# A change to a kernel

A Trainium2 kernel in raw Bass. Each change is traced through the code before it is run; then its result is given, and at the end why.

## The inputs

The reference program's inputs, by name, type and shape:

~~~text
x: float32 [6250, 256]
src: int32 [106250]
dst: int32 [106250]
L0_gnn_w0_w: float32 [256, 256]
L0_gnn_w0_b: float32 [256]
L0_gnn_w1_w: float32 [128, 256]
L0_gnn_w1_b: float32 [128]
L0_ffn_W1: float32 [256, 1024]
L0_ffn_b1: float32 [1024]
L0_ffn_Wg: float32 [1024, 8]
L0_ffn_bg: float32 [8]
L0_ffn_Wd: float32 [8, 1024, 256]
L0_ffn_bd: float32 [8, 256]
~~~

## The kernel

This version passes the check below. Parts that the changes do not touch are left out, as marked.

~~~python
import concourse.bass as bass
from concourse import mybir
from contextlib import ExitStack
P = 128
D = 256
DN = 128
HID = 1024
EXPERTS = 8
NODES = 6250
EDGES = 106250
EPS = 1e-5
TILES = 52
GT = 4
GROUPS = TILES // GT
GN = GT * P
# ... lines 16 to 37 stand in the diff
NOWHERE = 1 << 16
class Steps:
    def __init__(self, eng, sem):
        self.eng, self.sem, self.base, self.n = eng, sem, 0, 0
    def at(self, base):
        self.base, self.n = base, 0
    def done(self, ins):
        ins.then_inc(self.sem, 1)
        self.n += 1
        return ins
    def wait(self):
        self.eng.wait_ge(self.sem, self.base + self.n)
def build(nc, x, src_cols, dst_cols, dst_chunks, w01, b01, W1, b1, Wg, bg, Wd, bd, out):
    f32, f16, bf16, i32 = (mybir.dt.float32, mybir.dt.float16, mybir.dt.bfloat16, mybir.dt.int32)
    ALU, ACT, AX = mybir.AluOpType, mybir.ActivationFunctionType, mybir.AxisListType
    ds = bass.ds
    with ExitStack() as whole:
        def allocators(ctx):
            return (lambda n, s, d: ctx.enter_context(nc.sbuf_tensor(n, s, d)),
                    lambda n, s, d: ctx.enter_context(nc.psum_tensor(n, s, d)),
                    lambda n: ctx.enter_context(nc.semaphore(n)))
        sb, _, sem = allocators(whole)
# ... lines 60 to 64 left out
        sumT = sb("sumT", [P, TILES * P], f32)
        ident_f = sb("ident_f", [P, P], f32)
        ident_h = sb("ident_h", [P, P], f16)
        with ExitStack() as front:
            sbf, _, _ = allocators(front)
            v1p = sbf("v1p", [P, PARTS, TILES, DN], bf16)
            prepare(nc, allocators, x, w01, b01, residual, v1p, ident_f, ident_h,
                    f32, f16, bf16, i32, ALU, ACT, AX, ds)
            graph(nc, allocators, src_cols, dst_cols, dst_chunks, span_lo, span_hi, chunk_min, chunk_max, v1p, sumT, ident_h,
                  f32, f16, bf16, i32, ALU, ACT, AX, ds)
        ffn(nc, allocators, residual, sumT, ident_f, W1, b1, Wg, bg, Wd, bd, out,
            f32, f16, bf16, i32, ALU, ACT, AX, ds)
def flat2(ap):
    return ap.rearrange("p a d -> p (a d)")
def prepare(nc, allocators, x, w01, b01, residual, v1p, ident_f, ident_h,
            f32, f16, bf16, i32, ALU, ACT, AX, ds):
    with ExitStack() as ctx:
        sb, pb, sem = allocators(ctx)
        X = sb("X", [P, TILES, D], f32)
        XN = sb("XN", [P, GT, D], f32)
        Y = sb("Y", [P, GT, D], f32)
        W = sb("W", [P, 2, D + DN], f32)
# ... lines 87 to 91 left out
        xT = sb("xT", [P, 2, GN], f32)
        v1 = sb("v1", [P, GT, DN], f32)
        rest = sb("rest", [P, GT, DN], f32)
        tps = pb("tps", [P, 2, GN], f32)
        vps = pb("vps", [P, GT, 512], f32)
# ... lines 97 to 101 left out
        v1_used, res_ok, res_out, dve_own, pool_own = (sem("v1_used"), sem("res_ok"), sem("res_out"),
                                                       sem("dve_own"), sem("pool_own"))
        vps_free, dve_turn, act_turn, pool_turn = sem("vps_free"), sem("dve_turn"), sem("act_turn"), sem("pool_turn")
# ... lines 105 to 108 left out
        def _(sp):
# ... lines 110 to 112 left out
            with sp.Fori(1, GROUPS) as g:
                sp.wait_ge(x_in, g * 16)
                sp.dma_start(X[:, ds(g * GT, GT), :], x_t[:, ds(g * GT, GT), :]).then_inc(x_in, 16)
            with sp.Fori(0, GROUPS) as g:
                sp.wait_ge(res_ok, g + 1)
                sp.dma_start(res_t[:, ds(g * GT, GT), :], X[:, ds(g * GT, GT), :]).then_inc(res_out, 16)
            sp.wait_ge(res_out, GROUPS * 16)
        @block.gpsimd
        def _(pool):
# ... lines 122 to 127 left out
            pool.tensor_copy(ident_h[:, :], ident_f[:, :]).then_inc(consts, 1)
            with pool.Fori(0, GROUPS) as g:
                pool.wait_ge(hi_ok, g + 1)
                pool.sem_inc(pool_turn, 1)
                pool.tensor_tensor(rest[:, :, :], v1[:, :, :], v1p[:, 0, ds(g * GT, GT), :],
                                   ALU.subtract).then_inc(rest_ok, 1)
                pool.wait_ge(mid_ok, g + 1)
                pool.sem_inc(pool_turn, 1)
                pool.tensor_tensor(v1p[:, 2, ds(g * GT, GT), :], rest[:, :, :], v1p[:, 1, ds(g * GT, GT), :],
                                   ALU.subtract).then_inc(v1_used, 1)
        @block.vector
        def _(dve):
            with dve.Fori(0, GROUPS) as g:
# ... lines 141 to 151 left out
            def normalise(g):
                for u in range(GT):
                    last = nc.vector.tensor_scalar(XN[:, u, :], flat2(X[:, ds(g * GT + u, 1), :]),
                                                   flat2(moments[:, ds(g * GT + u, 1), 0:1]), rstd[:, ds(g * GT + u, 1)],
                                                   ALU.subtract, ALU.mult)
                last.then_inc(xn_ok, 1)
            def finish(g):
                dve.wait_ge(vps_ok, g + 1)
                for u in range(GT):
                    nc.vector.tensor_tensor(Y[:, u, :], vps[:, u, 0:D], bias[:, 0:D], ALU.add).then_inc(dve_own, 1)
                dve.wait_ge(v1_used, g + 1)
                for u in range(GT):
                    last = nc.vector.tensor_tensor(v1[:, u, :], vps[:, u, D:D + DN], bias[:, D:D + DN], ALU.add)
                last.then_inc(v1_ok, 1)
# ... lines 166 to 168 left out
                nc.vector.tensor_tensor(X[:, ds(g * GT, GT), :], X[:, ds(g * GT, GT), :], Y[:, :, :],
                                        ALU.add).then_inc(res_ok, 1)
                dve.wait_ge(res_ok, g + 1)
            normalise(0)
            with dve.Fori(0, GROUPS - 1) as g:
# ... lines 174 to 177 left out
            finish(GROUPS - 1)
        @block.scalar
        def _(act):
# ... lines 181 to 184 left out
            with act.Fori(0, GROUPS) as g:
                act.wait_ge(tps_ok, g + 1)
                nc.scalar.copy(xT[:, :, :], tps[:, :, :]).then_inc(xT_ok, 1)
                act.wait_ge(v1_ok, g + 1)
                act.sem_inc(act_turn, 1)
                nc.scalar.copy(v1p[:, 0, ds(g * GT, GT), :], v1[:, :, :]).then_inc(hi_ok, 1)
                act.wait_ge(rest_ok, g + 1)
                act.sem_inc(act_turn, 1)
                nc.scalar.copy(v1p[:, 1, ds(g * GT, GT), :], rest[:, :, :]).then_inc(mid_ok, 1)
        @block.tensor
        def _(pe):
# ... lines 196 to 198 left out
            with pe.Fori(0, GROUPS) as g:
                pe.wait_ge(xn_ok, g + 1)
                for u in range(GT):
                    for k in range(2):
                        last = nc.tensor.transpose(tps[:, k, u * P:(u + 1) * P],
                                                   XN[:, u, k * P:(k + 1) * P],
                                                   ident_f[:, :])
                last.then_inc(tps_ok, 1)
                pe.wait_ge(xT_ok, g + 1)
                pe.wait_ge(vps_free, g + 1)
                for u in range(GT):
                    for k in range(2):
                        last = nc.tensor.matmul(vps[:, u, 0:D + DN], xT[:, k, u * P:(u + 1) * P], W[:, k, :],
                                                start=(k == 0), stop=(k == 1))
                last.then_inc(vps_ok, 1)
def graph(nc, allocators, src_cols, dst_cols, dst_chunks, span_lo, span_hi, chunk_min, chunk_max, v1p, sumT, ident_h,
# ... lines 215 to 231 stand in the diff
        tmp_b = sb("tmp_b", [1, WINDOWS], f32)
        ranges = sb("ranges", [1, WINDOWS * 2], i32)
# ... lines 234 to 246 stand in the diff
        dst_f = take(CHUNKS_PAD, f32)
        ends = take(2 * CHUNK_TILES, f32)
        first_node = take(2 * WIN_TILES, f32)
        spans = take(2 * WIN_TILES, f32)
        edges_in, iotas, own, ends_ok, ends_out, rows_in = (sem("edges_in"), sem("iotas"), sem("own"),
                                                           sem("ends_ok"), sem("ends_out"), sem("rows_in"))
# ... lines 253 to 270 stand in the diff
            sp.dma_start(dst_by_chunk.rearrange("p (c e) -> p c e", e=P),
                         dst_chunks.rearrange("(c p) e -> p c e", p=P)).then_inc(edges_in, 16)
            sp.dma_start(dst_i, dst_cols[:, :]).then_inc(edges_in, 16)
            sp.dma_start(src_i, src_cols[:, :]).then_inc(edges_in, 16)
            sp.wait_ge(ends_ok, 1)
            with nc.allow_non_contiguous_dma(reason="a word per chunk, once"):
                sp.dma_start(chunk_min.rearrange("(c p) -> p c", p=P), ends[:, 0:CHUNK_TILES]).then_inc(ends_out, 16)
                sp.dma_start(chunk_max.rearrange("(c p) -> p c", p=P), ends[:, CHUNK_TILES:]).then_inc(ends_out, 16)
            sp.wait_ge(ends_out, 32)
            sp.dma_start(min_row, chunk_min[0:CHUNKS].rearrange("(a n) -> a n", a=1).to_broadcast([P, CHUNKS])).then_inc(rows_in, 16)
            sp.dma_start(max_row, chunk_max[0:CHUNKS].rearrange("(a n) -> a n", a=1).to_broadcast([P, CHUNKS])).then_inc(rows_in, 16)
            sp.wait_ge(spans_ok, 1)
            with nc.allow_non_contiguous_dma(reason="a word per window, once"):
                sp.dma_start(span_lo.rearrange("(c p) -> p c", p=P), spans[:, 0:WIN_TILES]).then_inc(spans_out, 16)
                sp.dma_start(span_hi.rearrange("(c p) -> p c", p=P), spans[:, WIN_TILES:]).then_inc(spans_out, 16)
            sp.wait_ge(spans_out, 32)
            sp.dma_start(lo_f[:, :], span_lo[0:WINDOWS].rearrange("(a n) -> a n", a=1)).then_inc(spans_in, 16)
            sp.dma_start(hi_f[:, :], span_hi[0:WINDOWS].rearrange("(a n) -> a n", a=1)).then_inc(spans_in, 16)
        @block.gpsimd
        def _(pool):
            pool.memset(zeros[:, :], 0.0).then_inc(zeroed, 1)
            pool.iota(iota_i, [[1, WCOL]], base=0, channel_multiplier=0).then_inc(iotas, 1)
# ... lines 293 to 314 stand in the diff
            def then(ins):
                step.done(ins)
                step.wait()
            dve.wait_ge(iotas, 4)
            dve.wait_ge(edges_in, 48)
            nc.vector.tensor_copy(iota_row[:, :], iota_i[:, 0:P])
            nc.vector.tensor_copy(iota_col[:, :], iota_i)
            nc.vector.tensor_scalar(win_row[:, :], win_i, -float(P), None, ALU.mult)
            nc.vector.tensor_scalar(win_col[:, :], win_i, -float(WIN), None, ALU.mult)
            nc.vector.tensor_scalar(first_node[:, 0:WIN_TILES], part_a[:, 0:WIN_TILES], 1.0, None, ALU.mult)
            nc.vector.tensor_scalar(first_node[:, WIN_TILES:], part_a[:, 0:WIN_TILES], float(WIN), None, ALU.add)
# ... lines 326 to 330 left out
            nc.vector.tensor_scalar(before, after, -1.0, float(CHUNKS + 1), ALU.mult, ALU.add)
            nc.vector.tensor_single_scalar(part_a, src_i, P - 1, ALU.bitwise_and)
            then(nc.vector.tensor_single_scalar(part_b, dst_i, 4, ALU.arith_shift_right))
            then(nc.vector.scalar_tensor_tensor(row_code[:, :], part_b, float(P), part_a, ALU.mult, ALU.add))
            then(nc.vector.tensor_single_scalar(part_a, src_i, 7, ALU.arith_shift_right))
            then(nc.vector.scalar_tensor_tensor(col_code[:, :], part_a, float(WIN), dst_i, ALU.mult, ALU.add))
# ... lines 337 to 343 left out
                                             op=ALU.max, axis=AX.X))
            nc.vector.tensor_scalar(spans[:, 0:WIN_TILES], spans[:, 0:WIN_TILES], -1.0, float(CHUNKS),
                                    ALU.mult, ALU.add).then_inc(spans_ok, 1)
            dve.wait_ge(spans_in, 32)
            then(nc.vector.tensor_tensor(tmp_a[:, :], hi_f[:, :], lo_f[:, :], ALU.subtract))
            then(nc.vector.tensor_reduce(out=longest[:, 0:1], in_=tmp_a[:, :], op=ALU.max, axis=AX.X))
            then(nc.vector.tensor_scalar(longest[:, 1:2], longest[:, 0:1], 1.0, None, ALU.max))
# ... lines 351 to 359 stand in the diff
                dve.wait_ge(ranges_used, r + 1)
                then(nc.vector.tensor_tensor(tmp_a[:, :], lo_f[:, :], hi_f[:, :], ALU.is_lt))
# ... lines 362 to 522 stand in the diff
    with ExitStack() as ctx:
        sb, _, _ = allocators(ctx)
        rows = nc.dram_tensor("rows", [TILES * P, 2 * D], f32, kind="Internal").ap()
        order = nc.dram_tensor("order", [SLOTS, 4], i32, kind="Internal").ap()
        w1 = sb("w1", [P, K1, HID], f32)
        b1c = sb("b1c", [P, KH], f32)
        wd = sb("wd", [P, KH, EXPERTS * D], f32)
        bdr = sb("bdr", [P, EXPERTS * D], f32)
        expert = sb("expert", [P, SLOT_TILES], i32)
        route(nc, allocators, residual, sumT, ident_f, W1, b1, Wg, bg, Wd, bd, rows, order, w1, b1c, wd, bdr, expert,
              f32, i32, ALU, ACT, AX, ds)
        experts(nc, allocators, ident_f, rows, order, w1, b1c, wd, bdr, expert, out,
                f32, i32, ALU, ACT, AX, ds)
def spread(ap, shape):
    return ap.unsqueeze(2).to_broadcast(shape)
def route(nc, allocators, residual, sumT, ident_f, W1, b1, Wg, bg, Wd, bd, rows, order, w1, b1c, wd, bdr, expert,
          f32, i32, ALU, ACT, AX, ds):
    with ExitStack() as ctx:
        sb, pb, sem = allocators(ctx)
        X = sb("rX", [P, TILES, D], f32)
        XN = sb("rXN", [P, GT, D], f32)
        nbT = sb("nbT", [P, GN], f32)
# ... lines 545 to 550 left out
        xT = sb("r_xT", [P, K1, GN], f32)
        H = sb("r_H", [P, KH, GN], f32)
        logits = sb("logits", [P, TILES, EXPERTS], f32)
        hflat = H[:, :, :].rearrange("p a b -> p (a b)")
        taken = [0]
        def take(*dims):
            n = dims[0] * (dims[1] if len(dims) > 1 else 1)
            taken[0] += n
            v = hflat[:, taken[0] - n:taken[0]]
# ... lines 560 to 566 left out
        tiles_i = take(EXPERTS).bitcast(i32)
# ... lines 568 to 572 left out
        ints = sb("ints", [P, TILES + SLOT_TILES + EXPERTS], i32)
        pos_i = sb("pos_i", [P, TILES], i32)
        entry = sb("entry", [P, TILES, 4], i32)
        blank = sb("blank", [P, SLOT_TILES, 4], i32)
        nb = pb("nb", [P, GN], f32)
        up = pb("r_up", [P, 2, 512], f32)
        tps = pb("r_tps", [P, K1, GN], f32)
        gate = pb("gate", [P, GT, EXPERTS], f32)
        before_ps = pb("before_ps", [P, 512], f32)
        total_ps = pb("total_ps", [P, 512], f32)
# ... lines 583 to 590 left out
        pe_turn, act_turn, dve_turn, pool_turn, pool_own = (sem("r_pe_turn"), sem("r_act_turn"), sem("r_dve_turn"),
# ... lines 592 to 598 left out
        def _(sp):
            sp.dma_start(X[:, 0:GT, :], res_t[:, 0:GT, :]).then_inc(x_in, 16)
            with sp.Fori(1, GROUPS) as g:
# ... lines 602 to 605 left out
            with sp.Fori(0, GROUPS) as g:
# ... lines 607 to 609 left out
            sp.wait_ge(rows_out, GROUPS * 32)
        @block.gpsimd
        def _(pool):
# ... lines 613 to 629 left out
            with pool.Fori(0, GROUPS) as g:
                pool.wait_ge(nb_free, g + 1)
                pool.sem_inc(pool_turn, 1)
                pool.tensor_copy(nbT[:, :], sumT[:, ds(g * GN, GN)]).then_inc(nb_in, 1)
# ... lines 634 to 641 left out
        def _(dve):
            step = Steps(dve, own)
            def then(ins):
                step.done(ins)
                step.wait()
            with dve.Fori(0, GROUPS) as g:
# ... lines 648 to 651 left out
                then(nc.vector.tensor_tensor(x, x, nb[:, :].rearrange("p (t n) -> p t n", n=DN), ALU.add))
                dve.sem_inc(nb_used, 1)
                for t in range(GT):
                    step.done(nc.vector.bn_stats(flat2(stats[:, ds(g * GT + t, 1), :]), flat2(X[:, ds(g * GT + t, 1), :])))
                assert step.n == 5
            step.at(GROUPS * 5)
# ... lines 658 to 663 left out
            def normalise(g):
                for u in range(GT):
                    last = nc.vector.tensor_scalar(XN[:, u, :], flat2(X[:, ds(g * GT + u, 1), :]),
                                                   flat2(mv[:, ds(g * GT + u, 1), 0:1]), rstd[:, ds(g * GT + u, 1)],
                                                   ALU.subtract, ALU.mult)
                last.then_inc(xn_ok, 1)
            def add_bias(g):
                dve.wait_ge(gate_ok, g + 1)
                dve.sem_inc(dve_turn, 1)
                nc.vector.tensor_tensor(logits[:, ds(g * GT, GT), :], gate[:, :, :],
                                        bgr[:, :].unsqueeze(1).to_broadcast([P, GT, EXPERTS]), ALU.add).then_inc(gate_used, 1)
            normalise(0)
            with dve.Fori(0, GROUPS - 1) as g:
# ... lines 677 to 681 left out
            add_bias(GROUPS - 1)
            dve.wait_ge(gate_used, GROUPS + 1)
            shape = [P, TILES, EXPERTS]
            then(nc.vector.tensor_reduce(out=top, in_=logits[:, :, :], op=ALU.max, axis=AX.X))
            nc.vector.tensor_tensor(cand, logits[:, :, :], spread(top, shape), ALU.subtract).then_inc(shift_ok, 1)
            dve.wait_ge(exp_ok, 1)
            then(nc.vector.tensor_reduce(out=top, in_=expo, op=ALU.add, axis=AX.X))
# ... lines 689 to 693 left out
            then(nc.vector.tensor_tensor(cand, prob, spread(weight, shape), ALU.is_equal))
            then(nc.vector.tensor_tensor(cand, cand, rank[:, :].unsqueeze(1).to_broadcast(shape), ALU.mult))
            then(nc.vector.tensor_reduce(out=top, in_=cand, op=ALU.max, axis=AX.X))
            step.done(nc.vector.tensor_tensor(sel, cand, spread(top, shape), ALU.is_equal))
            then(nc.vector.tensor_scalar(valid, ints[:, 0:TILES], float(NODES), None, ALU.is_lt))
            nc.vector.tensor_copy(entry[:, :, 2], weight.bitcast(i32)).then_inc(pos_ok, 1)
# ... lines 700 to 706 left out
            while far < TILES:
                step.done(nc.vector.tensor_copy(scan[b][:, 0:far, :], scan[a][:, 0:far, :]))
                then(nc.vector.tensor_tensor(scan[b][:, far:, :], scan[a][:, far:, :], scan[a][:, 0:TILES - far, :], ALU.add))
                a, b, far = b, a, 2 * far
            then(nc.vector.tensor_scalar(tiles_of, scan[a][:, TILES - 1, :], float(P - 1), None, ALU.add))
# ... lines 712 to 716 left out
            while far < EXPERTS:
                step.done(nc.vector.tensor_copy(e1[:, 0:far], e0[:, 0:far]))
                then(nc.vector.tensor_tensor(e1[:, far:], e0[:, far:], e0[:, 0:EXPERTS - far], ALU.add))
                e0, e1, far = e1, e0, 2 * far
            then(nc.vector.tensor_tensor(base, e0, tiles_of, ALU.subtract))
            then(nc.vector.tensor_scalar(base, base, float(P), None, ALU.mult))
            then(nc.vector.tensor_tensor(place, scan[a], total, ALU.subtract))
            then(nc.vector.tensor_tensor(place, place, before, ALU.add))
            then(nc.vector.tensor_tensor(place, place, base.unsqueeze(1).to_broadcast(shape), ALU.add))
            then(nc.vector.tensor_tensor(place, place, sel, ALU.mult))
            step.done(nc.vector.tensor_reduce(out=pos, in_=place, op=ALU.add, axis=AX.X))
            then(nc.vector.tensor_scalar(valid, valid, -float(NOWHERE), float(NOWHERE), ALU.mult, ALU.add))
# ... lines 729 to 736 left out
        def _(act):
# ... lines 738 to 749 left out
            with act.Fori(0, GROUPS) as g:
                act.wait_ge(tps_ok, g + 1)
                nc.scalar.copy(xT[:, :, :], tps[:, :, :]).then_inc(xT_ok, 1)
# ... lines 753 to 755 left out
            act.wait_ge(gate_ok, GROUPS)
# ... lines 757 to 760 left out
        def _(pe):
            pe.sem_inc(nb_free, 1)
            with pe.Fori(0, GROUPS) as g:
                pe.wait_ge(nb_in, g + 1)
                for t in range(GT):
                    last = nc.tensor.transpose(nb[:, t * P:(t + 1) * P], nbT[:, t * P:(t + 1) * P], ident_f[:, :])
                last.then_inc(nb_ok, 1)
# ... lines 768 to 771 left out
            def turn(g):
                pe.wait_ge(xn_ok, g + 1)
                for t in range(GT):
                    for k in range(K1):
                        last = nc.tensor.transpose(tps[:, k, t * P:(t + 1) * P], XN[:, t, k * P:(k + 1) * P], ident_f[:, :])
                last.then_inc(tps_ok, 1)
            def hidden(g):
                pe.wait_ge(xT_ok, g + 1)
                for j in range(KH):
                    pe.wait_ge(h_ok, g * KH + (j - 1 + 2))
                    for k in range(K1):
                        last = nc.tensor.matmul(up[:, j % 2, :], w1[:, k, j * P:(j + 1) * P], xT[:, k, :],
                                                start=(k == 0), stop=(k == K1 - 1))
                    last.then_inc(up_ok, 1)
            def logit(g):
                pe.wait_ge(h_ok, g * KH + (KH + 2))
                pe.wait_ge(gate_used, g + 1)
                for t in range(GT):
                    for j in range(KH):
                        last = nc.tensor.matmul(gate[:, t, :], H[:, j, t * P:(t + 1) * P], wg[:, j, :],
                                                start=(j == 0), stop=(j == KH - 1))
                last.then_inc(gate_ok, 1)
# ... lines 794 to 806 left out
def experts(nc, allocators, ident_f, rows, order, w1, b1c, wd, bdr, expert, out,
            f32, i32, ALU, ACT, AX, ds):
    with ExitStack() as ctx:
        sb, pb, sem = allocators(ctx)
        R = sb("R", [P, 2, GT, 2 * D], f32)
# ... lines 812 to 815 left out
        H = sb("e_H", [P, KH, GN], f32)
# ... lines 817 to 825 left out
        pe_turn, dve_turn, pool_turn = sem("e_pe_turn"), sem("e_dve_turn"), sem("e_pool_turn")
# ... lines 827 to 832 left out
        def _(pool):
            def gather(i, s):
# ... lines 835 to 837 left out
                pool.sem_inc(pool_turn, 1)
# ... lines 839 to 841 left out
            def scatter(i, s):
                pool.wait_ge(y_ok, i * (2 * GT) + (s + 1) * GT)
                pool.sem_inc(pool_turn, 1)
# ... lines 845 to 848 left out
            def written(i, s):
                pool.wait_ge(row_out[s], i * (16 * GT) + 16 * GT)
                pool.sem_inc(pool_turn, 1)
# ... lines 852 to 866 left out
        def _(dve):
            dve.wait_ge(who_in, 16)
            with dve.Fori(0, PAIRS_E) as i:
                for s in range(2):
                    dve.wait_ge(row_in[s], i * (16 * GT) + 16 * GT)
                    for u in range(GT):
# ... lines 873 to 877 left out
                        nc.vector.tensor_tensor(y, down[:, u % 2, 0:D], bdr[:, ds(e * D, D)], ALU.add).then_inc(down_used, 1)
                        dve.wait_ge(down_used, n + 3)
                        dve.sem_inc(dve_turn, 1)
                        nc.vector.scalar_tensor_tensor(y, y, flat2(who[:, ds(n, 1), 2:3].bitcast(f32)), R[:, s, u, 0:D],
                                                       ALU.mult, ALU.add).then_inc(y_ok, 1)
        @block.scalar
        def _(act):
            with act.Fori(0, 2 * PAIRS_E) as g:
                act.wait_ge(tps_ok, g + 1)
                nc.scalar.copy(xT[:, :, :], tps[:, :, :]).then_inc(xT_ok, 1)
# ... lines 888 to 891 left out
        def _(pe):
            def turn(i, s):
                pe.wait_ge(row_in[s], i * (16 * GT) + 16 * GT)
                for t in range(GT):
                    for k in range(K1):
                        last = nc.tensor.transpose(tps[:, k, t * P:(t + 1) * P], R[:, s, t, D + k * P:D + (k + 1) * P], ident_f[:, :])
                last.then_inc(tps_ok, 1)
            def hidden(i, s):
                g = i * 2 + s
                pe.wait_ge(xT_ok, g + 1)
                for j in range(KH):
                    pe.wait_ge(h_ok, g * KH + (j - 1 + 2))
                    for k in range(K1):
                        last = nc.tensor.matmul(up[:, j % 2, :], w1[:, k, j * P:(j + 1) * P], xT[:, k, :],
                                                start=(k == 0), stop=(k == K1 - 1))
                    last.then_inc(up_ok, 1)
            def products(i, s):
                pe.wait_ge(h_ok, (i * 2 + s) * KH + (KH + 2))
                for u in range(GT):
# ... lines 911 to 913 left out
                    pe.sem_inc(pe_turn, 1)
                    for j in range(KH):
                        last = nc.tensor.matmul(down[:, u % 2, 0:D], H[:, j, u * P:(u + 1) * P],
                                                wd[:, j, ds(e * D, D)], start=(j == 0), stop=(j == KH - 1))
                    last.then_inc(down_ok, 1)
# ... lines 919 to 961 left out
~~~

## The check

Each version is built for the chip and then run in the instruction-level simulator with its race detector on. The run must end, and the outputs must be finite and agree with the reference within bounds. A version can fail by a data race, a semaphore race, a deadlock, NaN or inf, wrong values, a read of memory that it has not written, or a refusal by the build. The simulator fills memory that was never written with NaN and refuses most reads of bytes that still belong to an earlier tile.

## Change 1, to the kernel above

~~~diff
--- before.py
+++ after.py
@@ -16,22 +16,26 @@
 SRC_TILES = 49
 SRC_PAD = 50
 WIN = 16
-WPG = GN // WIN
-WINDOWS = GROUPS * WPG
+CT = 3
+BANDS = -(-SRC_TILES // CT)
+BN = CT * P
+WPB = BN // WIN
+WINDOWS = BANDS * WPB
 WCOL = SRC_PAD * WIN
 HALF = WCOL // 2
+BT = 2
+BLOCK = BT * P
+BLOCKS = SRC_PAD // BT
 CHUNKS = -(-EDGES // P)
 CHUNK_TILES = -(-CHUNKS // P)
 CHUNKS_PAD = CHUNK_TILES * P
 WIN_TILES = -(-WINDOWS // P)
 WIN_PAD = WIN_TILES * P
 NO_NODE = 8192
-SUB = 16
-RING = 4
+UNIT = 3
+SUB = 5 * UNIT
 PARTS = 3
-PAIRS = (SRC_TILES - 1) // GT // 2
-BLOCKS = 2 * PAIRS + 1
-RESULTS = BLOCKS + 1
+assert WPB == BLOCKS - 1 and BANDS % 2 == 1 and SUB * P <= 2048
 K1, KH = D // P, HID // P
 SLOT_TILES = (NODES + EXPERTS * (P - 1)) // P
 SLOTS = SLOT_TILES * P
@@ -215,17 +219,18 @@
           f32, f16, bf16, i32, ALU, ACT, AX, ds):
     with ExitStack() as ctx:
         sb, pb, sem = allocators(ctx)
-        counts = sb("counts", [P, SRC_PAD, GN], f16)
-        countsT = sb("countsT", [P, 2, GT, GN], f16)
-        src_hot = sb("src_hot", [P, RING * P], f16)
-        pair_hot = sb("pair_hot", [P, RING * WCOL], f16)
+        counts = [sb("counts_even", [P, SRC_PAD, BN], f16), sb("counts_odd", [P, SRC_PAD, BN], f16)]
+        countsT = sb("countsT", [P, 2, CT * BLOCK], f16)
+        src_hot = sb("src_hot", [P, 2, UNIT, P], f16)
+        pair_hot = sb("pair_hot", [P, 2, UNIT, WCOL], f16)
         row_code = sb("row_code", [P, CHUNKS_PAD], f32)
         col_code = sb("col_code", [P, CHUNKS_PAD], f32)
         iota_row = sb("iota_row", [P, P], f16)
         iota_col = sb("iota_col", [P, WCOL], f16)
         win_row = sb("win_row", [P, WIN_PAD], f32)
         win_col = sb("win_col", [P, WIN_PAD], f32)
-        stage = sb("stage", [P, 2, GN], f32)
+        stage_s = sb("stage_s", [P, BLOCK], f32)
+        stage_d = sb("stage_d", [P, BN], f32)
         lo_f = sb("lo_f", [1, WINDOWS], f32)
         hi_f = sb("hi_f", [1, WINDOWS], f32)
         tmp_a = sb("tmp_a", [1, WINDOWS], f32)
@@ -234,13 +239,15 @@
         longest = sb("longest", [1, 2], f32)
         longest_i = sb("longest_i", [1, 2], i32)
         zeros = sb("zeros", [P, P], f16)
-        big = pb("big", [P, 4, 512], f32)
-        res = pb("res", [P, 2, 512], f32)
-        flat = counts[:, :, :].rearrange("p a b -> p (a b)")
-        taken = [0]
+        win_ps = [pb("win_even", [P, 2, 512], f32), pb("win_odd", [P, 2, 512], f32)]
+        turned = pb("turned", [P, 2 * 512], f32)
+        dst_ps = pb("dst_ps", [P, 512], f32)
+        src_ps = pb("src_ps", [P, 512], f32)
+        taken = {i32: 0, f32: 0}
         def take(n, dt):
-            taken[0] += n
-            return flat.bitcast(dt)[:, taken[0] - n:taken[0]]
+            taken[dt] += n
+            flat = counts[dt == f32][:, :, :].rearrange("p a b -> p (a b)")
+            return flat.bitcast(dt)[:, taken[dt] - n:taken[dt]]
         src_i, dst_i, part_a, part_b, dst_by_chunk = (take(CHUNKS_PAD, i32) for _ in range(5))
         win_i, iota_i, after_i = take(WIN_PAD, i32), take(WCOL, i32), take(CHUNKS, i32)
         min_row, max_row, after, before, found = (take(CHUNKS, f32) for _ in range(5))
@@ -253,18 +260,19 @@
         spans_ok, spans_out, spans_in = sem("spans_ok"), sem("spans_out"), sem("spans_in")
         ranges_ok, longest_ok, ranges_used = sem("ranges_ok"), sem("longest_ok"), sem("ranges_used")
         hot_ok, hot_free, win_ok, win_free = sem("hot_ok"), sem("hot_free"), sem("win_ok"), sem("win_free")
-        turned_ok, copied_a, copied_d = sem("turned_ok"), sem("copied_a"), sem("copied_d")
-        res_ok, stage_ok, stage_free, zeroed = sem("g_res_ok"), sem("stage_ok"), sem("stage_free"), sem("zeroed")
+        turned_ok, turned_free = sem("turned_ok"), sem("turned_free")
+        src_ok, src_staged, src_added = sem("src_ok"), sem("src_staged"), sem("src_added")
+        dst_ok, dst_staged, dst_added, zeroed = sem("dst_ok"), sem("dst_staged"), sem("dst_added"), sem("zeroed")
         pe_turn, act_turn, dve_turn, pool_turn = (sem("g_pe_turn"), sem("g_act_turn"), sem("g_dve_turn"),
                                                   sem("g_pool_turn"))
         block = ctx.enter_context(nc.Block())
         def passes(eng):
             eng.wait_ge(longest_ok, 1)
-            n = eng.value_load(longest_i[0:1, 0:1], min_val=1, max_val=CHUNKS + 2)
+            n = eng.value_load(longest_i[0:1, 0:1], min_val=1, max_val=CHUNKS)
             return eng.snap((n + (SUB - 1)) // SUB, min_val=1, max_val=CHUNKS // SUB + 1)
         def window_range(eng, w):
             lo = eng.value_load(ranges[0:1, ds(w * 2, 1)], min_val=0, max_val=CHUNKS)
-            hi = eng.value_load(ranges[0:1, ds(w * 2 + 1, 1)], min_val=2, max_val=CHUNKS + 2)
+            hi = eng.value_load(ranges[0:1, ds(w * 2 + 1, 1)], min_val=1, max_val=CHUNKS + SUB)
             return lo, hi
         @block.sync
         def _(sp):
@@ -293,22 +301,32 @@
             pool.iota(win_i, [[1, WIN_PAD]], base=0, channel_multiplier=0).then_inc(iotas, 1)
             pool.iota(after_i, [[1, CHUNKS]], base=1, channel_multiplier=0).then_inc(iotas, 1)
             pool.iota(part_a[:, 0:WIN_TILES], [[P * WIN, WIN_TILES]], base=0, channel_multiplier=WIN).then_inc(iotas, 1)
-            pool.memset(sumT[:, :], 0.0).then_inc(stage_free, 2)
+            pool.memset(sumT[:, :], 0.0).then_inc(src_added, 1)
+            pool.memset(stage_d[:, :], 0.0).then_inc(dst_added, 1)
             n_pass = passes(pool)
             with pool.Fori(0, n_pass) as r:
-                with pool.Fori(0, GROUPS) as g:
-                    done = pool.snap((r * GROUPS + g) * RESULTS)
-                    def add(k, node0, n, slot):
-                        pool.wait_ge(stage_ok, done + (k + 3))
-                        pool.wait_ge(stage_free, done + (k + 2))
+                with pool.Fori(0, BANDS) as g:
+                    band = pool.snap(r * BANDS + g)
+                    def add_sources(k):
+                        pool.wait_ge(src_staged, band * BLOCKS + (k + 2))
+                        pool.wait_ge(src_added, band * BLOCKS + (k + 1))
+                        pool.wait_ge(dst_added, band + 1)
                         pool.sem_inc(pool_turn, 1)
-                        pool.tensor_tensor(sumT[:, ds(node0, n)], sumT[:, ds(node0, n)], stage[:, slot, 0:n],
-                                           ALU.add).then_inc(stage_free, 1)
-                    add(0, g * GN, GN, 0)
-                    with pool.Fori(0, PAIRS) as q:
-                        for s in range(2):
-                            add(q * 2 + (s + 1), q * (2 * GN) + s * GN, GN, (s + 1) % 2)
-                    add(BLOCKS, 2 * PAIRS * GN, P, BLOCKS % 2)
+                        v = sumT[:, ds(k * BLOCK, BLOCK)]
+                        pool.tensor_tensor(v, v, stage_s[:, :], ALU.add).then_inc(src_added, 1)
+                    with pool.Fori(0, WPB) as k:
+                        add_sources(k)
+                    pool.wait_ge(dst_staged, band + 2)
+                    pool.wait_ge(src_added, band * BLOCKS + BLOCKS)
+                    pool.sem_inc(pool_turn, 1)
+                    v = sumT[:, ds(g * BN, BN)]
+                    pool.tensor_tensor(v, v, stage_d[:, :], ALU.add).then_inc(dst_added, 1)
+                    pool.wait_ge(dst_added, band + 2)
+                    pool.sem_inc(pool_turn, 1)
+                    pool.wait_ge(src_staged, band * BLOCKS + (BLOCKS + 1))
+                    pool.sem_inc(pool_turn, 1)
+                    v = sumT[:, (BLOCKS - 1) * BLOCK:BLOCKS * BLOCK]
+                    pool.tensor_tensor(v, v, stage_s[:, :], ALU.add).then_inc(src_added, 1)
         @block.vector
         def _(dve):
             step = Steps(dve, own)
@@ -351,9 +369,12 @@
             nc.vector.tensor_copy(longest_i[:, 0:1], longest[:, 1:2]).then_inc(longest_ok, 1)
             before_passes = step.n
             n_pass = passes(dve)
-            count = dve.alloc_register("hot_count")
-            slot = dve.alloc_register("hot_slot")
-            dve.reg_mov(count, 0)
+            made = dve.alloc_register("units_made")
+            need = dve.alloc_register("units_needed")
+            marks = [dve.alloc_register("units_even"), dve.alloc_register("units_odd")]
+            dve.reg_mov(made, 0)
+            for m in marks:
+                dve.reg_mov(m, 0)
             table = ranges[:, :].rearrange("p (w two) -> p w two", two=2)
             with dve.Fori(0, n_pass) as r:
                 step.at(r * 10 + before_passes)
@@ -362,161 +383,167 @@
                 then(nc.vector.tensor_scalar(tmp_b[:, :], lo_f[:, :], float(-CHUNKS), None, ALU.add))
                 then(nc.vector.tensor_tensor(tmp_b[:, :], tmp_b[:, :], tmp_a[:, :], ALU.mult))
                 then(nc.vector.tensor_scalar(table[:, :, 0], tmp_b[:, :], float(CHUNKS), None, ALU.add))
-                then(nc.vector.tensor_scalar(tmp_b[:, :], lo_f[:, :], 2.0, None, ALU.add))
+                then(nc.vector.tensor_scalar(tmp_b[:, :], lo_f[:, :], 1.0, None, ALU.add))
                 then(nc.vector.tensor_tensor(tmp_b[:, :], tmp_b[:, :], hi_f[:, :], ALU.max))
                 then(nc.vector.tensor_scalar(lo_f[:, :], lo_f[:, :], float(SUB), None, ALU.add))
                 then(nc.vector.tensor_tensor(tmp_b[:, :], tmp_b[:, :], lo_f[:, :], ALU.min))
-                then(nc.vector.tensor_scalar(tmp_b[:, :], tmp_b[:, :], float(-(CHUNKS + 2)), None, ALU.add))
+                then(nc.vector.tensor_scalar(tmp_b[:, :], tmp_b[:, :], float(-(CHUNKS + 1)), None, ALU.add))
                 then(nc.vector.tensor_tensor(tmp_b[:, :], tmp_b[:, :], tmp_a[:, :], ALU.mult))
-                nc.vector.tensor_scalar(table[:, :, 1], tmp_b[:, :], float(CHUNKS + 2), None, ALU.add).then_inc(ranges_ok, 1)
+                nc.vector.tensor_scalar(table[:, :, 1], tmp_b[:, :], float(CHUNKS + 1), None, ALU.add).then_inc(ranges_ok, 1)
                 dve.wait_ge(ranges_ok, r + 1)
                 dve.sem_inc(dve_turn, 1)
-                with dve.Fori(0, GROUPS) as g:
-                    with dve.Fori(0, WPG) as j:
-                        w = dve.snap(g * WPG + j, min_val=0, max_val=WINDOWS - 1)
+                with dve.Fori(0, WINDOWS // 2) as j:
+                    for s in range(2):
+                        w = dve.snap(j * 2 + s, min_val=0, max_val=WINDOWS - 1)
                         lo, hi = window_range(dve, w)
-                        with dve.Fori(lo, hi) as c_any:
-                            c = dve.snap(c_any, min_val=0, max_val=CHUNKS + 1)
-                            dve.reg_alu(slot, count, RING - 1, ALU.bitwise_and)
-                            s = dve.snap(slot, min_val=0, max_val=RING - 1)
-                            dve.reg_add(count, count, 1)
-                            dve.wait_ge(hot_free, dve.snap(count))
+                        dve.reg_mov(need, marks[s])
+                        with dve.Fori(lo, hi, UNIT) as c_any:
+                            c = dve.snap(c_any, min_val=0, max_val=CHUNKS + SUB)
+                            dve.wait_ge(hot_free, dve.snap(need) + 1)
                             dve.sem_inc(dve_turn, 1)
-                            nc.vector.tensor_scalar(src_hot[:, ds(s * P, P)], iota_row[:, :], row_code[:, ds(c, 1)],
-                                                    win_row[:, ds(w, 1)], ALU.subtract, ALU.is_equal).then_inc(hot_ok, 1)
-                            nc.vector.tensor_scalar(pair_hot[:, ds(s * WCOL, WCOL)], iota_col[:, :],
-                                                    col_code[:, ds(c, 1)], win_col[:, ds(w, 1)],
-                                                    ALU.subtract, ALU.is_equal).then_inc(hot_ok, 1)
-                    turned = dve.snap((r * GROUPS + g) * BLOCKS)
-                    def copy(b, s, n):
-                        dve.wait_ge(turned_ok, turned + (b + 1))
-                        nc.vector.tensor_copy(countsT[:, s, 0:2, 0:n], big[:, 0:2, 0:n]).then_inc(copied_d, 1)
-                    with dve.Fori(0, PAIRS) as q:
-                        for s in range(2):
-                            copy(q * 2 + s, s, GN)
-                    copy(2 * PAIRS, 0, P)
+                            for u in range(UNIT):
+                                nc.vector.tensor_scalar(src_hot[:, s, u, :], iota_row[:, :], row_code[:, ds(c + u, 1)],
+                                                        win_row[:, ds(w, 1)], ALU.subtract, ALU.is_equal)
+                                last = nc.vector.tensor_scalar(pair_hot[:, s, u, :], iota_col[:, :],
+                                                               col_code[:, ds(c + u, 1)], win_col[:, ds(w, 1)],
+                                                               ALU.subtract, ALU.is_equal)
+                            last.then_inc(hot_ok, 1)
+                            dve.reg_add(made, made, 1)
+                            dve.reg_mov(need, made)
+                        dve.reg_mov(marks[s], made)
         @block.scalar
         def _(act):
             act.sem_inc(win_free, 2)
+            act.sem_inc(turned_free, 1)
+            act.sem_inc(src_staged, 1)
+            act.sem_inc(dst_staged, 1)
             n_pass = passes(act)
+            def window(built, k, s, buf):
+                act.wait_ge(win_ok, built * WPB + (k + 1))
+                act.sem_inc(act_turn, 1)
+                nc.scalar.copy(counts[buf][:, :, ds(k * WIN, WIN)].rearrange("p (b h) w -> p b h w", b=2),
+                               win_ps[s][:, :, 0:HALF].rearrange("p b (h w) -> p b h w", w=WIN)).then_inc(win_free, 1)
+            def turned_copy(band, k, s):
+                act.wait_ge(turned_ok, band * BLOCKS + (k + 1))
+                nc.scalar.copy(countsT[:, s, :], turned[:, 0:CT * BLOCK]).then_inc(turned_free, 1)
+            def sources(band, k):
+                act.wait_ge(src_ok, band * BLOCKS + (k + 1))
+                act.wait_ge(src_added, band * BLOCKS + (k + 1))
+                nc.scalar.copy(stage_s[:, :], src_ps[:, 0:BLOCK]).then_inc(src_staged, 1)
+            def multiply_step(band, k, s):
+                turned_copy(band, k + 1, 1 - s)
+                sources(band, k)
+            def end_of_band(band):
+                act.wait_ge(dst_ok, band + 1)
+                act.wait_ge(dst_added, band + 1)
+                nc.scalar.copy(stage_d[:, :], dst_ps[:, 0:BN]).then_inc(dst_staged, 1)
+                sources(band, BLOCKS - 1)
             with act.Fori(0, n_pass) as r:
-                with act.Fori(0, GROUPS) as g:
-                    group = act.snap(r * GROUPS + g)
-                    with act.Fori(0, WPG // 2) as j:
-                        for s in range(2):
-                            act.wait_ge(win_ok, group * WPG + j * 2 + (s + 1))
-                            act.sem_inc(act_turn, 1)
-                            nc.scalar.copy(counts[:, :, ds(j * (2 * WIN) + s * WIN, WIN)].rearrange("p (b h) w -> p b h w", b=2),
-                                           big[:, 2 * s:2 * s + 2, 0:HALF].rearrange("p b (h w) -> p b h w", w=WIN)
-                                           ).then_inc(win_free, 1)
-                    def copy(b, s, n):
-                        act.wait_ge(turned_ok, group * BLOCKS + (b + 1))
-                        nc.scalar.copy(countsT[:, s, 2:4, 0:n], big[:, 2:4, 0:n]).then_inc(copied_a, 1)
-                    def result(k, slot, n):
-                        act.wait_ge(res_ok, group * RESULTS + (k + 1))
-                        act.wait_ge(stage_free, group * RESULTS + (k + 1))
-                        nc.scalar.copy(stage[:, slot, 0:n], res[:, slot, 0:n]).then_inc(stage_ok, 1)
-                    with act.Fori(0, PAIRS) as q:
-                        for s in range(2):
-                            copy(q * 2 + s, s, GN)
-                            result(q * 2 + s, s, GN)
-                    copy(2 * PAIRS, 0, P)
-                    result(2 * PAIRS, 0, GN)
-                    result(BLOCKS, 1, P)
+                with act.Fori(0, WPB // 2) as q:
+                    for s in range(2):
+                        window(r * BANDS, q * 2 + s, s, 0)
+                with act.Fori(0, BANDS // 2) as i:
+                    for odd in range(2):
+                        band = act.snap(r * BANDS + i * 2 + odd)
+                        turned_copy(band, 0, 0)
+                        with act.Fori(0, WPB // 2) as q:
+                            for s in range(2):
+                                window(band + 1, q * 2 + s, s, 1 - odd)
+                                multiply_step(band, q * 2 + s, s)
+                        end_of_band(band)
+                band = act.snap(r * BANDS + (BANDS - 1))
+                turned_copy(band, 0, 0)
+                with act.Fori(0, WPB // 2) as q:
+                    for s in range(2):
+                        multiply_step(band, q * 2 + s, s)
+                end_of_band(band)
         @block.tensor
         def _(pe):
             pe.wait_ge(zeroed, 1)
-            pe.sem_inc(hot_free, RING)
-            pe.sem_inc(copied_a, 1)
-            pe.sem_inc(copied_d, 1)
-            pe.sem_inc(stage_ok, 2)
+            pe.sem_inc(hot_free, 1)
             pe.sem_inc(ranges_used, 1)
             n_pass = passes(pe)
-            count = pe.alloc_register("hot_seen")
-            slot = pe.alloc_register("hot_slot_pe")
-            pe.reg_mov(count, 0)
+            seen = pe.alloc_register("units_seen")
+            pe.reg_mov(seen, 0)
+            def window(r, g, k, s):
+                w = pe.snap(g * WPB + k, min_val=0, max_val=WINDOWS - 1)
+                lo, hi = window_range(pe, w)
+                pe.wait_ge(win_free, r * WINDOWS + w + 1)
+                pe.sem_inc(pe_turn, 1)
+                for b in range(2):
+                    nc.tensor.matmul(win_ps[s][:, b, HALF:HALF + 1], zeros[:, :], zeros[:, 0:1], start=True, stop=False)
+                with pe.Fori(lo, hi, UNIT) as _c:
+                    pe.reg_add(seen, seen, 1)
+                    pe.wait_ge(hot_ok, pe.snap(seen))
+                    for u in range(UNIT):
+                        for b in range(2):
+                            last = nc.tensor.matmul(win_ps[s][:, b, 0:HALF], src_hot[:, s, u, :],
+                                                    pair_hot[:, s, u, b * HALF:(b + 1) * HALF], start=False, stop=False)
+                    last.then_inc(hot_free, 1)
+                for b in range(2):
+                    last = nc.tensor.matmul(win_ps[s][:, b, HALF:HALF + 1], zeros[:, :], zeros[:, 0:1], start=False, stop=True)
+                last.then_inc(win_ok, 1)
+            def turn(band, k, buf):
+                pe.wait_ge(turned_free, band * BLOCKS + (k + 1))
+                pe.sem_inc(pe_turn, 1)
+                for t in range(CT):
+                    for u in range(BT):
+                        last = nc.tensor.matmul(turned[:, (t * BT + u) * P:(t * BT + u + 1) * P],
+                                                flat2(counts[buf][:, ds(k * BT + u, 1), t * P:(t + 1) * P]),
+                                                ident_h[:, :], start=True, stop=True)
+                last.then_inc(turned_ok, 1)
+            def to_destinations(k, buf, first, final):
+                for u in range(BT):
+                    for part in range(PARTS):
+                        last = nc.tensor.matmul(dst_ps[:, 0:BN], flat2(v1p[:, part, ds(k * BT + u, 1), :]),
+                                                flat2(counts[buf][:, ds(k * BT + u, 1), :]),
+                                                start=(first and u == 0 and part == 0),
+                                                stop=(final and u == BT - 1 and part == PARTS - 1))
+                return last
+            def to_sources(band, g, k, s):
+                pe.wait_ge(turned_free, band * BLOCKS + (k + 2))
+                pe.wait_ge(src_staged, band * BLOCKS + (k + 1))
+                pe.sem_inc(pe_turn, 1)
+                for t in range(CT):
+                    for part in range(PARTS):
+                        last = nc.tensor.matmul(src_ps[:, 0:BLOCK], flat2(v1p[:, part, ds(g * CT + t, 1), :]),
+                                                countsT[:, s, t * BLOCK:(t + 1) * BLOCK],
+                                                start=(t == 0 and part == 0), stop=(t == CT - 1 and part == PARTS - 1))
+                last.then_inc(src_ok, 1)
+            def multiply_step(band, g, k, s, buf):
+                to_destinations(k, buf, False, False)
+                turn(band, k + 1, buf)
+                to_sources(band, g, k, s)
+            def start_of_band(band, buf):
+                pe.wait_ge(win_free, band * WPB + (WPB + 2))
+                pe.wait_ge(dst_staged, band + 1)
+                turn(band, 0, buf)
+                nc.tensor.matmul(dst_ps[:, BN:BN + 1], zeros[:, :], zeros[:, 0:1], start=True, stop=False)
+            def end_of_band(band, g, buf):
+                to_destinations(BLOCKS - 1, buf, False, True).then_inc(dst_ok, 1)
+                to_sources(band, g, BLOCKS - 1, 0)
             with pe.Fori(0, n_pass) as r:
                 pe.wait_ge(ranges_ok, r + 1)
                 pe.sem_inc(pe_turn, 1)
-                with pe.Fori(0, GROUPS) as g:
-                    group = pe.snap(r * GROUPS + g)
-                    pe.wait_ge(copied_a, group * BLOCKS + 1)
-                    pe.wait_ge(copied_d, group * BLOCKS + 1)
-                    pe.sem_inc(pe_turn, 1)
-                    with pe.Fori(0, WPG // 2) as j:
-                        for half in range(2):
-                            w = pe.snap(g * WPG + j * 2 + half, min_val=0, max_val=WINDOWS - 1)
-                            lo, hi = window_range(pe, w)
-                            pe.wait_ge(win_free, group * WPG + j * 2 + (half + 1))
-                            def item(start):
-                                pe.reg_alu(slot, count, RING - 1, ALU.bitwise_and)
-                                s = pe.snap(slot, min_val=0, max_val=RING - 1)
-                                pe.reg_add(count, count, 1)
-                                pe.wait_ge(hot_ok, pe.snap(count) * 2)
-                                pe.sem_inc(pe_turn, 1)
-                                for b in range(2):
-                                    last = nc.tensor.matmul(big[:, 2 * half + b, 0:HALF], src_hot[:, ds(s * P, P)],
-                                                            pair_hot[:, ds(s * WCOL + b * HALF, HALF)],
-                                                            start=start, stop=False)
-                                last.then_inc(hot_free, 1)
-                            item(True)
-                            with pe.Fori(lo + 1, hi) as c:
-                                item(False)
-                            for b in range(2):
-                                last = nc.tensor.matmul(big[:, 2 * half + b, 0:1], zeros[:, :], zeros[:, 0:1],
-                                                        start=False, stop=True)
-                            last.then_inc(win_ok, 1)
-                    def turn(b, n_src):
-                        for u in range(n_src):
-                            for t in range(GT):
-                                last = nc.tensor.matmul(big[:, t, u * P:(u + 1) * P],
-                                                        counts[:, ds(b * GT + u, 1), t * P:(t + 1) * P].rearrange("p a n -> p (a n)"),
-                                                        ident_h[:, :], start=True, stop=True)
-                        last.then_inc(turned_ok, 1)
-                    def to_sources(b, s, k, slot, n):
-                        pe.wait_ge(copied_a, group * BLOCKS + (b + 2))
-                        pe.wait_ge(copied_d, group * BLOCKS + (b + 2))
-                        pe.wait_ge(stage_ok, group * RESULTS + (k + 1))
-                        pe.sem_inc(pe_turn, 1)
-                        for t in range(GT):
-                            for part in range(PARTS):
-                                last = nc.tensor.matmul(res[:, slot, 0:n],
-                                                        v1p[:, part, ds(g * GT + t, 1), :].rearrange("p a n -> p (a n)"),
-                                                        countsT[:, s, t, 0:n],
-                                                        start=(t == 0 and part == 0), stop=(t == GT - 1 and part == PARTS - 1))
-                        last.then_inc(res_ok, 1)
-                    pe.wait_ge(win_free, group * WPG + (WPG + 2))
-                    pe.sem_inc(pe_turn, 1)
-                    turn(0, GT)
-                    pe.wait_ge(stage_ok, group * RESULTS + 1)
-                    pe.sem_inc(pe_turn, 1)
-                    def to_destinations(h, first, final):
-                        for part in range(PARTS):
-                            last = nc.tensor.matmul(res[:, 0, :], v1p[:, part, ds(h, 1), :].rearrange("p a n -> p (a n)"),
-                                                    counts[:, ds(h, 1), :].rearrange("p a n -> p (a n)"),
-                                                    start=(first and part == 0), stop=(final and part == PARTS - 1))
-                        return last
-                    to_destinations(0, True, False)
-                    with pe.Fori(0, (SRC_TILES - 1) // GT - 1) as q:
-                        for u in range(GT):
-                            to_destinations(q * GT + (u + 1), False, False)
-                    for u in range(GT):
-                        last = to_destinations(SRC_TILES - GT + u, False, u == GT - 1)
-                    last.then_inc(res_ok, 1)
-                    def turn_next(b, n_src):
-                        pe.wait_ge(copied_a, group * BLOCKS + (b + 1))
-                        pe.wait_ge(copied_d, group * BLOCKS + (b + 1))
-                        pe.sem_inc(pe_turn, 1)
-                        turn(b, n_src)
-                    with pe.Fori(0, PAIRS - 1) as q:
-                        for s in range(2):
-                            turn_next(q * 2 + (s + 1), GT)
-                            to_sources(q * 2 + s, s, q * 2 + (s + 1), (s + 1) % 2, GN)
-                    turn_next(2 * PAIRS - 1, GT)
-                    to_sources(2 * PAIRS - 2, 0, 2 * PAIRS - 1, 1, GN)
-                    turn_next(2 * PAIRS, 1)
-                    to_sources(2 * PAIRS - 1, 1, 2 * PAIRS, 0, GN)
-                    to_sources(2 * PAIRS, 0, BLOCKS, 1, P)
+                with pe.Fori(0, WPB // 2) as q:
+                    for s in range(2):
+                        window(r, 0, q * 2 + s, s)
+                with pe.Fori(0, BANDS // 2) as i:
+                    for odd in range(2):
+                        g = pe.snap(i * 2 + odd)
+                        band = pe.snap(r * BANDS + g)
+                        start_of_band(band, odd)
+                        with pe.Fori(0, WPB // 2) as q:
+                            for s in range(2):
+                                window(r, g + 1, q * 2 + s, s)
+                                multiply_step(band, g, q * 2 + s, s, odd)
+                        end_of_band(band, g, odd)
+                band = pe.snap(r * BANDS + (BANDS - 1))
+                start_of_band(band, 0)
+                with pe.Fori(0, WPB // 2) as q:
+                    for s in range(2):
+                        multiply_step(band, BANDS - 1, q * 2 + s, s, 0)
+                end_of_band(band, BANDS - 1, 0)
                 pe.sem_inc(ranges_used, 1)
 def ffn(nc, allocators, residual, sumT, ident_f, W1, b1, Wg, bg, Wd, bd, out,
         f32, f16, bf16, i32, ALU, ACT, AX, ds):
~~~

### Trace

1. Hunks in order.
 - Constants: BANDS, BN, WPB, BLOCK, BLOCKS, UNIT, SUB and an assert replace WPG, PAIRS, RING and RESULTS.
 - Allocation: two `counts`, smaller `countsT`, `src_hot`/`pair_hot` of [2, UNIT], `stage_s`, `stage_d`.
 - PSUM and scratch: `win_ps` pair, `turned`, `dst_ps`, `src_ps`; `take` split by dtype.
 - Semaphores: `turned_free`, `src_*`, `dst_*`; new bounds in `passes` and `window_range`.
 - Pool: `add_sources` and one destination add per band.
 - DVE: range table constants, and units of three chunks with `made`, `need`, `marks`.
 - ACT and PE: windows of band g+1 interleaved with the products of band g.

2. Constants. BANDS = ceil(49/3) = 17, BN = 384, WPB = 24, WINDOWS = 408, BLOCKS = 25. CHUNKS = 831, CHUNKS_PAD = 896, WIN_PAD = 512. The assert holds: 24 == 24, 17 is odd, 15*128 = 1920 <= 2048, so counts stay exact in f16. Destination columns reach 17*384 = 6528 and sources 25*256 = 6400, both inside `sumT`'s 6656. `v1p` tiles reach 16*3+2 = 50 and 49, below 52.

3. Space. The two counts take 76800 bytes, countsT 3072, hot buffers 11136, stages 2560, v1p 39936, sumT 26624. With the small tables this is about 184 KB against roughly 208 KiB usable, and unseen lines 60 to 64 would have to be large to matter. PSUM: 2+2 banks of `win_ps`, 2 of `turned`, 1 and 1, exactly 8. The six `turned` slots of 128 columns split at slot 4, a bank edge, so no matmul crosses.

4. Scratch in counts. `counts[dt == f32]` puts i32 in even and f32 in odd. The i32 words are 4480+512+800+831 = 6623 of 9600; the f32 words are 4155+896+14+8+8 = 5081. Could ACT overwrite scratch still in use? Its first write waits `win_ok`, which follows PE's `hot_ok`, which follows every DVE setup step and the DMAs those steps waited on. That closes it.

5. Ranges. An active window gets [lo, min(max(lo+1, hi), lo+15)); an empty one gets [831, 832). DVE and PE step by 3. Could rounding up count a chunk twice across passes? A clipped range is exactly 15, a multiple of 3, so it does not run over. An unclipped one ends at hi, and chunks past hi hold no edge of that window, so their one-hots in `src_hot` miss. An empty window reads columns 831 to 833, padding inside 896. Padding values come from unseen lines; NO_NODE = 8192 would give (512-407)*128, outside 0..127. The ten `then` calls still match `step.at(r * 10 + before_passes)`.

6. Hot buffers. `hot_free` starts at 1. First window s=0: need 0, wait 1, write slot 0, made 1. A second unit of that window waits 2, the first being consumed. Window 1 starts with marks[1] = 0 and writes slot 1 at once. Window 2 uses marks[0], the count when window 0 ended, so slot 0's last unit must be consumed. PE takes units in the same order with `seen`. Is one `hot_ok` for six writes enough? The increment is on the last, and VectorE runs as a strict FIFO.

7. Window PSUM. PE waits `r * WINDOWS + w + 1`; with 2 initial credits, window W needs W-1 copies, so W-2 is out of its bank. The zero matmul with start=True writes only column 400 and clears the bank's bits, so the first real matmul overwrites and later ones add; this is the PSUM page of the Trainium skill on `first_mm` clearing bits over the whole bank. The same holds for `dst_ps` at column 384. ACT reads 0:400 and 0:384, all written.

8. Turned and countsT. `turn(band, k)` waits band*25+k+1, which with one initial credit means all earlier copies are done. At k=0, PE turns block 1, then `to_sources(0)` waits copy 0. ACT copies block k+1 into slot 1-s, last read by `to_sources(k-1)`, issued before `turn(k+1)`; the TensorE page says matmuls complete in program order, so `turned_ok` covers it. At k=23, s=1, block 24 goes to slot 0, which `to_sources(band, g, BLOCKS - 1, 0)` reads.

9. Counts reuse. ACT writes band+1 into buffer 1-odd while PE reads odd. That buffer's last reader, band-1, was issued before the window whose `win_ok` ACT waits for. At a pass end band 16 uses buffer 0 and the next pass starts in buffer 0; the same order covers it. `start_of_band` waits 24*band+26: 2 credits plus every copy through this band.

10. Deadlock between PE and ACT? In iteration k PE issues window k, destinations, turn k+1, sources k. ACT does window k, copy k+1, staging k, in the same order. PE's `src_staged >= band*25+k+1` is met by staging k-1. At the end PE gives `dst_ok`, then sources 24; ACT stages d, then s. The next `start_of_band` waits dst_staged band+2, given by that copy. No cycle.

11. Pool. Block k waits src_staged band*25+k+2 and its own previous add. After 24 adds src_added is band*25+25, which the destination add waits for; block 24 then waits dst_added band+2 and leaves band*25+26, just what the next band's first add wants. ACT's staging waits band*25+k+1 and band+1, so neither stage is overwritten before it is added. The first adds are covered by the two memsets' increments, so overlapping `sumT` regions are always ordered.

12. Semaphore origin. Each credit of `src_staged`, `dst_staged`, `turned_free` and `win_free` now comes from ACT, which also makes the later increments; `src_added` and `dst_added` come from Pool alone, `hot_free` from PE. No two engines can meet one wait.

13. Builder matters. `(n + (SUB - 1)) // SUB` now divides by 15 instead of 16, and `Fori(lo, hi, UNIT)` takes a step with register bounds that need not divide. The Trainium skill does not say how either lowers. Bounds agree: (831+14)//15 = 56 = 831//15+1, and w reaches 16*24+23 = 407. PE also holds a few more live registers. These stay residual doubts.

14. Weighing. No fault was found in order, values or memory. The riskiest new access is ACT's write of the next band's counts beside PE's reads; `act.wait_ge(win_ok, built * WPB + (k + 1))` closes it. What could still fail is the build on the division or on registers. The forecast is that it passes.

Verdict before the run: it passes the check (chance of passing: 75 in 100).

### Result

The version passed the check.

## Why change 1 passed

A near version failed with a data race:

~~~text
RaceCondition: Single-core race (core 0)
WRITE(stage_s) without proper synchronization with prior op READ(stage_s) which is Pool instruction #81, but this WRITE is only synchronized with Pool instructions through #79.
Prior Instruction I-615 :  PL TensorTensor out=[dt.float32@sumT_set+6144:[[6656, 128], [1, 256]]] in=[dt.float32@sumT_set+6144:[[6656, 128], [1, 256]], dt.float32@stage_s_set:[[512, 128], [1, 256]]] op=AluOpType.add  update:S[src_added]++1
Current Instruction I-1120 : ACT TensorCopy wait:S[src_added]>=R[Activation_tmp_1116] out=[dt.float32@stage_s_set:[[512, 128], [1, 256]]] in=[dt.float32@src_ps_set:[[512, 128], [1, 256]]]  update:S[src_staged]++1
~~~

From that version to this one (the hunks that bear on the fault; one other is left out):

~~~diff
--- before.py
+++ after.py
@@ -230,5 +230,5 @@
         win_row = sb("win_row", [P, WIN_PAD], f32)
         win_col = sb("win_col", [P, WIN_PAD], f32)
-        stage_s = sb("stage_s", [P, 2, BLOCK], f32)
+        stage_s = sb("stage_s", [P, BLOCK], f32)
         stage_d = sb("stage_d", [P, BN], f32)
         lo_f = sb("lo_f", [1, WINDOWS], f32)
@@ -302,5 +302,5 @@
             pool.iota(after_i, [[1, CHUNKS]], base=1, channel_multiplier=0).then_inc(iotas, 1)
             pool.iota(part_a[:, 0:WIN_TILES], [[P * WIN, WIN_TILES]], base=0, channel_multiplier=WIN).then_inc(iotas, 1)
-            pool.memset(sumT[:, :], 0.0).then_inc(src_added, 2)
+            pool.memset(sumT[:, :], 0.0).then_inc(src_added, 1)
             pool.memset(stage_d[:, :], 0.0).then_inc(dst_added, 1)
             n_pass = passes(pool)
@@ -328,5 +327,5 @@
                     pool.sem_inc(pool_turn, 1)
                     v = sumT[:, (BLOCKS - 1) * BLOCK:BLOCKS * BLOCK]
-                    pool.tensor_tensor(v, v, stage_s[:, 0, :], ALU.add).then_inc(src_added, 1)
+                    pool.tensor_tensor(v, v, stage_s[:, :], ALU.add).then_inc(src_added, 1)
         @block.vector
         def _(dve):
@@ -428,16 +427,16 @@
                 act.wait_ge(turned_ok, band * BLOCKS + (k + 1))
                 nc.scalar.copy(countsT[:, s, :], turned[:, 0:CT * BLOCK]).then_inc(turned_free, 1)
-            def sources(band, k, s):
+            def sources(band, k):
                 act.wait_ge(src_ok, band * BLOCKS + (k + 1))
                 act.wait_ge(src_added, band * BLOCKS + (k + 1))
-                nc.scalar.copy(stage_s[:, s, :], src_ps[:, 0:BLOCK]).then_inc(src_staged, 1)
+                nc.scalar.copy(stage_s[:, :], src_ps[:, 0:BLOCK]).then_inc(src_staged, 1)
             def multiply_step(band, k, s):
                 turned_copy(band, k + 1, 1 - s)
-                sources(band, k, s)
+                sources(band, k)
             def end_of_band(band):
                 act.wait_ge(dst_ok, band + 1)
                 act.wait_ge(dst_added, band + 1)
                 nc.scalar.copy(stage_d[:, :], dst_ps[:, 0:BN]).then_inc(dst_staged, 1)
-                sources(band, BLOCKS - 1, 0)
+                sources(band, BLOCKS - 1)
             with act.Fori(0, n_pass) as r:
                 with act.Fori(0, WPB // 2) as q:
~~~

The easiest place to break is reuse of `stage_s`. ACT's wait, `act.wait_ge(src_added, band * BLOCKS + (k + 1))`, reads the same in both versions. With one buffer and `pool.memset(sumT[:, :], 0.0).then_inc(src_added, 1)`, it is met only when all band*25+k earlier adds are done, so no staging copy can overwrite a block that Pool still has to add.

The near version had two slots and an initial increment of 2, so the same wait allowed one add to be outstanding. That is right only while slots alternate. BLOCKS is 25, an odd count: block 24 went to slot 0 through `sources(band, BLOCKS - 1, 0)`, and block 0 of the next band went to slot 0 again. For that copy the wait is (band+1)*25+1, and two of it are the initial increment, so only (band+1)*25-1 adds were required and block 24's was not among them.

The message names exactly that read: the Pool add at `sumT_set+6144`, which is 24*256, against ACT's copy I-1120 into `stage_s`. Pool was ordered through #79, the read is #81; #79 is likely block 23's add. The rule comes from the code's counts and the message.

The trace in hindsight. The forecast was right. Step 11 decided it: one initial increment, 24 adds give band*25+25, block 24 leaves band*25+26, and ACT's staging wait covers every earlier add. Recounted, these hold, as do the 6623 and 5081 scratch words, the eight banks, the ten `then` calls and the 56 passes.



Step 3 left lines 60 to 64 open, and step 5's padding rested on unseen lines. Step 13's "a few more live registers" was a guess: the printed `alloc_register` calls on PE fall from two to one, and on DVE rise from two to four. The pass settles the build's division, stepped loops and registers, and the unseen padding for this input; it settles nothing about the chip.

To carry over. When a change moves a staging buffer between one and two slots, recount the initial increment against the consumer count, and follow the slot index across the loop's end: an odd number of uses per trip puts the last and the next first use in the same slot.
